# A change to a kernel

A Trainium2 kernel in raw Bass. Each change is traced through the code before it is run; then its result is given, and at the end why.

## The inputs

The reference program's inputs, by name, type and shape:

~~~text
x: float32 [1250, 768]
src: int32 [20000]
dst: int32 [20000]
L0_gnn_W1: float32 [768, 768]
L0_gnn_att_src1: float32 [768]
L0_gnn_att_dst1: float32 [768]
L0_gnn_b1: float32 [768]
L0_gnn_W2: float32 [768, 768]
L0_gnn_att_src2: float32 [768]
L0_gnn_att_dst2: float32 [768]
L0_gnn_b2: float32 [768]
L1_gnn_W1: float32 [768, 2048]
L1_gnn_a1_src: float32 [4, 512]
L1_gnn_a1_dst: float32 [4, 512]
L1_gnn_b1: float32 [2048]
L1_gnn_W2: float32 [2048, 768]
L1_gnn_a2_src: float32 [1, 768]
L1_gnn_a2_dst: float32 [1, 768]
L1_gnn_b2: float32 [768]
~~~

## The kernel

This version passes the check below. Parts that the changes do not touch are left out, as marked.

~~~python
import concourse.bass as bass
from concourse import mybir
from contextlib import ExitStack
N, E, D, HEADS, HID = 1250, 20000, 768, 4, 512
T = 125
NT = N // T
PAIRS = NT // 2
KD = D // 128
KH = HID // 128
HALF = D // 2
CP = 2 * T
CH = 4
# ... lines 13 to 19 left out
NATT = 3 + HEADS
LAST = NATT - 1
def gnn(nc, x, src, dst, W1a, s1a, d1a, b1a, W2a, s2a, d2a, b2a, W1b, s1b, d1b, b1b, W2b, s2b, d2b, b2b, out):
# ... lines 23 to 26 left out
    with ctx:
        def sb(name, shape, dt):
            return ctx.enter_context(nc.sbuf_tensor(name, shape, dt))
        def sem(name):
            return ctx.enter_context(nc.semaphore(name))
        def pair(name):
            return [sem(name + "0"), sem(name + "1")]
# ... lines 34 to 50 left out
        stage = sb("stage", [128, 2, D], f32)
# ... lines 52 to 56 left out
        acol = sb("acol", [128, 3, NT, 2 * HEADS], f32)
        mtile = sb("mtile", [128, 2], f32)
        started = sb("started", [128, 4], f32)
        wct = sb("wct", [128, 2], f32)
        M = sb("M", [128, NT], f32)
        asc = sb("asc", [128, 2, NT], f32)
        pc = sb("pc", [128, 4, 2], f32)
        col = sb("col", [128, 2, 6], f32)
        rstd = sb("rstd", [128, 2, 2], f32)
        expo = sb("expo", [128, 1], f32)
        tab = sb("tab", [1, 3 * NT], i32)
        h0_hi = hb[:, 0:NT * HW0].rearrange("p (s f) -> p s f", f=HW0)
        h0_lo = hb[:, NT * HW0:2 * NT * HW0].rearrange("p (s f) -> p s f", f=HW0)
        h1_hi = hb[:, 0:NT * HW1].rearrange("p (s f) -> p s f", f=HW1)
        h1_lo = hb[:, NT * HW1:2 * NT * HW1].rearrange("p (s f) -> p s f", f=HW1)
        TAIL = 2 * NT * HW1
        WA, WB, WC = KD * (D + 2), KD * (HID + AC), KH * (D + 2)
        w0_hi = wb[:, 0:WA].rearrange("p (k f) -> p k f", f=D + 2)
        w0_lo = wb[:, WA:2 * WA].rearrange("p (k f) -> p k f", f=D + 2)
        w1_hi = wb[:, 0:WB].rearrange("p (k f) -> p k f", f=HID + AC)
        w1_lo = wb[:, WB:2 * WB].rearrange("p (k f) -> p k f", f=HID + AC)
        w2_hi = wb[:, 2 * WB:2 * WB + WC].rearrange("p (k f) -> p k f", f=D + 2)
        w2_lo = hb[:, TAIL:TAIL + WC].rearrange("p (k f) -> p k f", f=D + 2)
        CT3 = CT[:, :].rearrange("p (s d) -> p s d", d=N)
        flatP = P[:, :, :].rearrange("p s d -> p (s d)")
        iota = flatP[:, 0:625].bitcast(f16)
        flat_stage = stage[:, :, :].rearrange("p u f -> p (u f)")
        oh_src = [t.bitcast(f16) for t in (flatP[:, 625:1250], flatP[:, 1250:1875], flat_stage[:, 0:625], flat_stage[:, 625:1250],
                                           brow[:, 0:625])]
        oh_dst = [flat_stage[:, 1250 + 63 * q:1250 + 63 * (q + 1)].bitcast(f16) for q in range(CH)] + [brow[:, 625:688].bitcast(f16)]
        zeros = flatP[:, 2001:2064].bitcast(f16)
        ecol = ring[:, 0, 0:2 * CH * NS].rearrange("p (q c) -> p q c", q=2 * CH)
        edge = ring[:, 1, 0:64]
        selfcol = ring[:, 1, 64:64 + NT]
        C = [arow[:, :], attv[:, :, :].rearrange("p n f -> p (n f)")[:, 0:N]]
        CTw = CT[:, :].bitcast(i32)
        CTf = CT[:, :].bitcast(f32)
        dst_i, src_i = CTw[0:NS, 0:EC], CTw[0:NS, EC:2 * EC]
        dst_f, src_f = CTf[0:NS, 2 * EC:3 * EC], CTf[0:NS, 3 * EC:4 * EC]
        ps_o = ctx.enter_context(nc.psum_tensor("ps_o", [128, 4, 512], f32))
        ps_h2 = ctx.enter_context(nc.psum_tensor("ps_h2", [128, 2, 512], f32))
        ps_t = ctx.enter_context(nc.psum_tensor("ps_t", [128, 512], f32))
        ps_a = ctx.enter_context(nc.psum_tensor("ps_a", [128, 512], f32))
        ps_c = ps_o[:, 0:3, :].rearrange("p b f -> p (b f)")
        ps_ct = [ps_h2[:, 0, :], ps_h2[:, 1, :], ps_t[:, :]]
        s_edges, s_x_const, s_conv, s_const = sem("s_edges"), sem("s_x_const"), sem("s_conv"), sem("s_const")
        s_etr, s_ecol, s_prep, s_tabps, s_tab = sem("s_etr"), sem("s_ecol"), sem("s_prep"), sem("s_tabps"), sem("s_tab")
        s_ltr, s_iota = sem("s_ltr"), sem("s_iota")
        s_oh, s_used, s_self, s_cdone = sem("s_oh"), sem("s_used"), sem("s_self"), sem("s_cdone")
        s_cev, s_mk, s_mst, s_ctr, s_ctev = sem("s_cev"), sem("s_mk"), pair("s_mst"), sem("s_ctr"), sem("s_ctev")
        s_wst, s_att, s_whi, s_wlo, s_wcol, s_wcs, s_hcol, s_w1lo = (pair("s_wst"), sem("s_att"), sem("s_whi"), sem("s_wlo"), sem("s_wcol"),
                                                                 sem("s_wcs"), sem("s_hcol"), sem("s_w1lo"))
        s_nat, s_tr, s_thi, s_tlo, s_tuse = pair("s_nat"), sem("s_tr"), sem("s_thi"), sem("s_tlo"), sem("s_tuse")
        s_oev, s_hhi, s_ones = sem("s_oev"), sem("s_hhi"), sem("s_ones")
        s_ml, s_mx, s_mcol = pair("s_ml"), sem("s_mx"), sem("s_mcol")
# ... lines 112 to 118 stand in the diff
        s_sum, s_mean, s_sq, s_var, s_pow, s_fin, s_xst = (sem("s_sum"), sem("s_mean"), sem("s_sq"), sem("s_var"),
                                                           sem("s_pow"), sem("s_fin"), pair("s_xst"))
        FINAL = (1, LAST)
        def head(j): return j - 2 if 2 <= j < LAST else None
        def h_phase(j): return j not in FINAL
        def hw(j): return HID if head(j) is not None else D
        def ky(j): return KH if head(j) is not None else KD
        def tb(j): return 0 if j == 0 else 2 * NT + 2 * NT * head(j)
        def tg(j): return tb(j) + NT
        def ob(j): return {0: 0, 1: 2 * NT, LAST: 3 * NT + 2 * NT * HEADS}[j] if head(j) is None else 3 * NT + 2 * NT * head(j)
        def og(j): return ob(j) + (NT if h_phase(j) else 0)
        def ahead(j): return j > 2 and j != LAST
        def hh(j): return j * NT
        def h2b(j): return 0 if j == 0 else (1 + head(j)) * NT
        AS = {j: acol[0:T, min(j, 1) if j < 2 else (1 if j < LAST else 2), :, :] for j in range(NATT)}
        AS[0], AS[1] = acol[0:T, 0, :, 0:2], acol[0:T, 0, :, 2:4]
        AS[LAST] = acol[0:T, 2, :, 0:2]
        def as_of(j): return AS[j][:, :, 0 if head(j) is None else 2 * head(j)]
        def ad_of(j): return AS[j][:, :, 1 if head(j) is None else 2 * head(j) + 1]
        events = []
        def event(key, w, n, k0, c0, width, hi=None, lo=None, att=None, raw=None, ring=True):
            prev = events[-1] if events else None
            e = dict(key=key, w=w, n=n, k0=k0, c0=c0, width=width, hi=hi, lo=lo, att=att, raw=raw, ring=ring, prev=prev,
                     first=sum(e["n"] for e in events),
                     att_first=sum(1 for e in events if e["att"]),
                     col_first=sum(2 * e["n"] for e in events if e["att"]),
                     hi_first=sum(e["n"] for e in events if e["hi"] is not None),
                     own_first=sum(e["n"] for e in events if e["att"] and e["hi"] is not None),
                     slot_first=[sum(e["n"] // 2 if e["ring"] else e["n"] * (1 - q) for e in events) for q in range(2)])
            events.append(e)
        RAW1 = 2 * KD
        def att1(g):
            event("W1b_att%d" % g, W1b, KD, 0, HID * g, HID, att=(s1b, d1b, g), raw=lambda c: RAW1 + AC * c + 2 * g)
        event("W1a", W1a, KD, 0, 0, D, w0_hi, w0_lo, (s1a, d1a, None))
        att1(1)
        event("W2a_att", W2a, KD, 0, 0, D, att=(s2a, d2a, None), raw=lambda c: 2 * c)
        att1(2)
        event("W2a", W2a, KD, 0, 0, D, w0_hi, w0_lo)
        att1(3)
        att1(0)
        for g in range(HEADS):
            event("W1b%d" % g, W1b, KD, 0, HID * g, HID, w1_hi, w1_lo)
            event("W2b%d" % g, W2b, KH, KH * g, 0, D, w2_hi, w2_lo, (s2b, d2b, 0), ring=False)
        EV = {e["key"]: e for e in events}
        def done(key): return EV[key]["first"] + EV[key]["n"]
        AT = {("H", 0): ("W1b_att1", "W2a_att", "W1b_att2"), ("G", 0): ("W2a", "W1b_att3", "W1b_att0"), ("G", 1): (None, "W1b0", None)}
        for g in range(HEADS):
            AT["H", 2 + g] = "W2b%d" % g
            if g + 1 < HEADS:
                AT["G", 2 + g] = (None, "W1b%d" % (g + 1), None)
        def weights_at(chunk, phase, j, i, u, points=(0, 1, 2), halves=False):
            at = AT.get((phase, j))
            if isinstance(at, str):
                if 1 in points and (u == 1 or halves) and not (isinstance(i, int) and i == PAIRS - 1):
                    chunk(at, i, None, *((u,) if halves else ()))
# ... lines 174 to 194 left out
        BACK = [stage[0:T, 0, :], stage[0:T, 1, :], attv[0:T, 0, :], attv[0:T, 1, :], nat[0:T, 0, :], nat[0:T, 1, :]]
        def back(t): return ring[0:T, t % 2, :] if t >= NT - 2 else BACK[t % len(BACK)]
        def back_loads(j, t): return (0 if j == 1 else 1 + (t % len(BACK) < NT - 2 - len(BACK))) + t // len(BACK) + 1
        EARLY = 3
# ... lines 199 to 203 left out
            with eng.Fori(1, PAIRS - 1, 1) as i:
                body(i)
            if before_last:
                before_last()
            body(PAIRS - 1)
        def rows(i, u): return bass.ds(i * CP + u * T, T)
        def tile_of(i, u): return bass.ds(2 * i + u, 1)
        block = ctx.enter_context(nc.Block())
        @block.sync
        def _(sp):
            sp.dma_start(dst_i, dst.rearrange("(c e) -> c e", e=EC)).then_inc(s_edges, 16)
            sp.dma_start(src_i, src.rearrange("(c e) -> c e", e=EC)).then_inc(s_edges, 16)
            def chunk(key, h, q):
                ev = EV[key]
                w, c = ev["width"], number(ev, h, q)
                if ev["att"] and isinstance(h, int) and c == 0:
                    vectors(ev)
                g = ev["first"] + c
                if not isinstance(h, int) or not ev["ring"] or (ev["prev"] and not ev["prev"]["ring"]):
                    sp.wait_ge(s_wlo, g)
                elif g >= 2:
                    sp.wait_ge(s_wlo, g - 1)
                rows_ = bass.ds(128 * (ev["k0"] + c), 128)
                sp.dma_start(stage[:, q or 0, 0:w], ev["w"][rows_, ev["c0"]:ev["c0"] + w]).then_inc(s_wst[q or 0], 16)
            def vectors(ev):
                va, vd, g = ev["att"]
                if ev["col_first"]:
                    sp.wait_ge(s_wcol, ev["col_first"])
                for n, v in enumerate((va, vd)):
                    row = v.rearrange("(a f) -> a f", a=1) if g is None else v[g:g + 1, :]
                    w = ev["width"]
                    sp.dma_start(attv[:, n, 0:w], row.broadcast_to([128, w])).then_inc(s_att, 16)
            def bias(j):
                if j:
                    sp.wait_ge(s_oev, og(j - 1) + NT)
                else:
                    sp.wait_ge(s_cdone, NT)
                w = hw(j)
                b = BIAS[j][w * head(j):w * (head(j) + 1)] if head(j) is not None else BIAS[j]
                sp.dma_start(brow[:, 0:w], b.rearrange("(a f) -> a f", a=1).broadcast_to([128, w])).then_inc(s_b, 16)
            def mask_load(j, i, u):
                if not (isinstance(i, int) and j == 0 and i == 0):
                    sp.wait_ge(s_mx, NT * j + 2 * i + u - 1)
                sp.dma_start(mask[0:T, u, :], mask_dram[rows(i, u), :]).then_inc(s_ml[u], 16)
            for c in range(KD):
                chunk("W1a", c // 2, c % 2)
            for t in range(NT):
                sp.wait_ge(s_mk, t + 1)
                sp.dma_start(mask_dram[T * t:T * (t + 1), :], mask[0:T, t % 2, :]).then_inc(s_mst[t % 2], 16)
            for u in range(2):
                sp.wait_ge(s_mst[u], 16 * PAIRS)
            sp.wait_ge(s_ctev, 3 * NT)
            def load_back(j, t):
                sp.wait_ge(s_hst[t % 2], 16 * (hst(j - 1) + t // 2 + 1))
                if t == 0:
                    sp.wait_ge(s_wlo, done("W1b_att0" if j == 1 else "W2b%d" % (HEADS - 1)))
# ... lines 260 to 266 stand in the diff
                if at and not isinstance(at, str) and at[1] and EV[at[1]]["att"]:
                    vectors(EV[at[1]])
            for j in range(NATT):
                def in_h(i):
                    for u in range(2):
                        if ahead(j):
                            mask_load(j, i, u)
                    for u in range(2):
                        weights_at(chunk, "H", j, i, u)
                def in_g(i):
                    for u in range(2):
                        if not ahead(j) and not (isinstance(i, int) and i == PAIRS - 1):
                            mask_load(j, i + 1, u)
                    for u in range(2):
                        weights_at(chunk, "G", j, i, u)
                if h_phase(j):
                    pairs(sp, in_h, lambda: vectors_before_loop("H", j))
                for u in range(2):
                    if not ahead(j):
                        mask_load(j, 0, u)
                if j in FINAL:
                    for t in range(4):
                        load_back(j, t)
                bias(j)
                if j in FINAL:
                    for t in range(4, NT - 2):
                        load_back(j, t)
                pairs(sp, in_g, lambda: vectors_before_loop("G", j))
            for u in range(2):
                sp.wait_ge(s_hst[u], 16 * (1 + HEADS) * PAIRS)
                sp.wait_ge(s_xst[u], 16 * 2 * PAIRS)
        @block.gpsimd
        def _(pool):
            g = nc.gpsimd
            g.memset(ident[:, :], 0.0).then_inc(s_iota, 1)
            g.memset(edge[0:NT, 20:30], 1.0).then_inc(s_iota, 1)
            g.memset(ones[:, :], 1.0)
            g.memset(expo[:, :], -0.5)
            g.memset(zeros[:, :], 0.0)
            g.iota(iota[:, :], pattern=[[1, N]], base=0, channel_multiplier=0, allow_small_or_imprecise_dtypes=True)
            g.iota(selfcol[:, :], pattern=[[T, NT]], base=0, channel_multiplier=1, allow_small_or_imprecise_dtypes=True)
            g.iota(edge[:, 0:NT], pattern=[[T, NT]], base=0, channel_multiplier=0, allow_small_or_imprecise_dtypes=True)
            g.iota(edge[:, 10:11], pattern=[[1, 1]], base=-NS, channel_multiplier=1, allow_small_or_imprecise_dtypes=True)
            g.iota(edge[:, 11:12], pattern=[[1, 1]], base=1, channel_multiplier=1, allow_small_or_imprecise_dtypes=True)
            pool.wait_ge(s_iota, 2)
            g.affine_select(out=ident[:, :], in_=ident[:, :], compare_op=ALU.not_equal, fill=1.0, base=0,
                            pattern=[[-1, 128]], channel_multiplier=1)
            g.affine_select(out=edge[0:NT, 20:30], in_=edge[0:NT, 20:30], compare_op=ALU.is_gt, fill=0.0, base=0,
                            pattern=[[1, NT]], channel_multiplier=-1).then_inc(s_const, 1)
            def load_tile(srcd, j, i, u):
                t = tb(j) + 2 * i + u
                if not (j == 0 and isinstance(i, int) and i == 0):
                    if not (j == 2 and isinstance(i, int) and i == 0):
                        pool.wait_ge(s_tr, 2 * (t - 1))
                pool.dma_start(nat[0:T, u, :], srcd[rows(i, u), :]).then_inc(s_nat[u], 16)
            def p_low(j, i):
                pool.wait_ge(s_phi, NT * j + 2 * i + 2)
                g.tensor_tensor(p_lo[0:T, 1, :, :], P[0:T, :, T:CP], p_hi[0:T, 1, :, :].bitcast(f32), ALU.subtract)\
                    .then_inc(s_plo[1], 1)
            def h2_load(j, i, u):
                pool.wait_ge(s_hst[u], 16 * (hst(j) + i))
                pool.dma_start(ring[0:T, u, :], h2_dram[rows(i, u), :]).then_inc(s_rl[u], 16)
            def h2_store(j, i, u):
                pool.wait_ge(s_h2ev, h2b(j) + 2 * i + u + 1)
                pool.dma_start(h2_dram[rows(i, u), :], ring[0:T, u, :]).then_inc(s_hst[u], 16)
            for u in range(2):
                load_tile(x, 0, 0, u)
            for c in range(KD):
                pool.wait_ge(s_whi, c + 1)
                g.tensor_tensor(w0_lo[:, c, 0:D], stage[:, c % 2, 0:D], w0_hi[:, c, 0:D].bitcast(f32), ALU.subtract).then_inc(s_w1lo, 1)
            for j in range(NATT):
                f = NT * (j == LAST)
                if h_phase(j):
                    pairs(pool, lambda i: [load_tile(x if j == 0 else x1_dram, j, i, u) for u in range(2)
                                           if not (isinstance(i, int) and i == 0)])
                    more = head(j) is not None and head(j) > 0
                    if more:
                        for u in range(2):
                            h2_load(j, 0, u)
                    p_low(j, 0)
                    def step(i):
                        if not (isinstance(i, int) and i == PAIRS - 1):
                            p_low(j, i + 1)
                        for u in range(2):
                            if isinstance(i, int) and i == PAIRS - 1 and ahead(j + 1):
                                load_tile(x1_dram, j + 1, 0, u)
                            h2_store(j, i, u)
                            if more and not (isinstance(i, int) and i == PAIRS - 1):
# ... lines 355 to 363 stand in the diff
                        res_load(0, u)
                    p_low(j, 0)
                    def finish(i):
                        for u in range(2):
                            n = f + 2 * i + u
                            pool.wait_ge(s_var, n + 1)
                            g.tensor_tensor(rstd[0:T, u, 0:1], col[0:T, u, 5:6], expo[0:T, :], ALU.pow).then_inc(s_pow, 1)
                            pool.wait_ge(s_pow, 2 * n + 1)
                            g.tensor_tensor(rstd[0:T, u, 1:2], col[0:T, u, 3:4], rstd[0:T, u, 0:1], ALU.mult).then_inc(s_pow, 1)
                            last = isinstance(i, int) and i == PAIRS - 1
                            if not last:
                                res_load(i + 1, u)
                            elif j == 1 and u == 1:
                                next_block(0)
                            if u == 0 and not last:
                                p_low(j, i + 1)
                            pool.wait_ge(s_fin, n + 1)
                            pool.dma_start((x1_dram if j == 1 else out)[rows(i, u), :], nat[0:T, u, :]).then_inc(s_xst[u], 16)
                    def next_block(u):
                        pool.wait_ge(s_xst[u], 16 * PAIRS)
                        load_tile(x1_dram, 2, 0, u)
                    pairs(pool, finish)
                    if j == 1:
                        next_block(1)
        @block.scalar
        def _(act):
            a = nc.scalar.activation
            def chunk(key, h, q):
                ev = EV[key]
                c = number(ev, h, q)
                if ev["hi"] is None:
                    return
                if isinstance(h, int) and c == 0:
                    free(key)
                act.wait_ge(s_wst[q or 0], 16 * (ev["slot_first"][q or 0] + h + 1))
                o = ev["hi"][:, c, 0:ev["width"]] if isinstance(h, int) else \
                    ev["hi"][:, bass.ds(c, 1), 0:ev["width"]].rearrange("p a f -> p (a f)")
                a(o, stage[:, q or 0, 0:ev["width"]], ACT.Copy).then_inc(s_whi, 1)
            def free(key):
                if w_free(key):
                    act.wait_ge(s_tuse, w_free(key))
                if key == "W2b0":
                    act.wait_ge(s_agg, 2 * NT)
            def free_before_loop(phase, j):
                at = AT.get((phase, j))
                if at and not isinstance(at, str) and at[1] and EV[at[1]]["hi"] is not None:
                    free(at[1])
            def transposed(t, u, K, func, rounds=(0, 1)):
                n = K // 2
                for r in rounds:
                    act.wait_ge(s_tr, 2 * t + r + 1)
                    if r == 0 and not (isinstance(t, int) and t < 2):
                        act.wait_ge(s_tuse, t - 1)
                    a(tr_hi[:, u, n * r:n * (r + 1), :], ps_t[:, 0:n * T].rearrange("p (k n) -> p k n", n=T), func)\
                        .then_inc(s_thi, 1)
            def h_tile(j, i, u):
                t = tb(j) + 2 * i + u
                w = hw(j)
                h = h0_hi if w == D else h1_hi
                act.wait_ge(s_tuse, t + 1)
                if w == D:
                    o = h[0:T, tile_of(i, u), 0:D].rearrange("p a (b f) -> p (a b) f", b=2)
                    a(o, ps_o[0:T, 2 * u:2 * u + 2, 0:HALF], ACT.Copy).then_inc(s_hhi, 1)
                else:
                    o = h[0:T, tile_of(i, u), 0:w].rearrange("p a (b f) -> p (a b) f", b=2)
                    a(o, ps_o[0:T, 2 * u:2 * u + 2, 0:w // 2], ACT.Copy).then_inc(s_hhi, 1)
# ... lines 430 to 443 left out
            def p_high(j, i, u):
                p = NT * j + 2 * i + u
                first = isinstance(i, int) and i == 0
                if u == 0 and first:
# ... lines 448 to 450 left out
                    a(p_hi[0:T, u, 0:PAIRS, :], P[0:T, 0:PAIRS, 0:T], ACT.Copy).then_inc(s_phalf, 1)
# ... lines 452 to 456 left out
            def split_high(j, tiles):
                for t in tiles:
                    if t == 0:
                        act.wait_ge(s_agg, NT * j)
                    if t < NT - 2:
                        act.wait_ge(s_back[t % len(BACK)], 16 * back_loads(j, t))
                    else:
                        act.wait_ge(s_h2ev, h2b(j - 1) + t + 1)
                    a(h0_hi[0:T, t, 0:D], back(t), ACT.Copy).then_inc(s_hhi, 1)
            def normalised(j, i, u):
                f = NT * (j == LAST) + 2 * i + u
                act.wait_ge(s_pow, 2 * f + 2)
                a(nat[0:T, u, :], nat[0:T, u, :], ACT.Identity, scale=rstd[0:T, u, 0:1], bias=rstd[0:T, u, 1:2]).then_inc(s_fin, 1)
            def evac(j, i, u):
                n = NT * j + 2 * i + u
                if j in FINAL:
                    f = NT * (j == LAST) + 2 * i + u
# ... lines 474 to 479 left out
            def aggregate(j):
# ... lines 481 to 487 left out
                def body(i):
                    peeled = isinstance(i, int)
                    more = not (peeled and i == PAIRS - 1)
                    for u, before in ((0, (i - 1, 1)), (1, (i, 0))):
                        has = not (peeled and i == 0 and u == 0)
                        tt = tg(j) + 2 * before[0] + before[1] if j not in FINAL and has else None
                        if j in FINAL:
# ... lines 495 to 527 left out
                if j in FINAL:
                    normalised(j, PAIRS - 1, 0)
                evac(j, PAIRS - 1, 1)
                if j in FINAL:
                    normalised(j, PAIRS - 1, 1)
                if j not in FINAL:
# ... lines 534 to 550 left out
            for j in range(NATT):
# ... lines 552 to 581 left out
                else:
                    split_high(j, range(EARLY))
                    for k in range(3):
                        row(j, k)
                    split_high(j, range(EARLY, NT))
                aggregate(j)
        @block.vector
        def _(dve):
            v = nc.vector
            def chunk(key, h, q, half=None):
# ... lines 592 to 611 left out
                if ev["hi"] is not None and key != "W1a":
                    dve.wait_ge(s_whi, ev["hi_first"] + c + 1)
                    ins = v.tensor_tensor(at(ev["lo"], 0, w), stage[:, u, 0:w], at(ev["hi"], 0, w).bitcast(f32), ALU.subtract)
                if ev["att"]:
# ... lines 616 to 619 left out
                    else:
# ... lines 621 to 624 left out
                        ins = v.tensor_tensor(at(ev["lo"], w, w + 2), wct[:, :], at(ev["hi"], w, w + 2).bitcast(f32), ALU.subtract)
                ins.then_inc(s_wlo, 1)
            def columns(hi, lo, w, raw, n, last, count):
# ... lines 628 to 631 left out
                v.tensor_tensor(lo[:, :, w:w + n], r, hi[:, :, w:w + n].bitcast(f32), ALU.subtract).then_inc(s_hcol, 1)
            def low(t, u, K, relu, rounds=(0, 1)):
                n = K // 2
                for r in rounds:
# ... lines 636 to 639 left out
                    if relu:
                        v.scalar_tensor_tensor(out=o, in0=p, scalar=0.0, in1=h, op0=ALU.max, op1=ALU.subtract)\
                            .then_inc(s_tlo, 1)
                    else:
                        v.tensor_tensor(o, p, h, ALU.subtract).then_inc(s_tlo, 1)
            def h_low(j, i, u):
                w = hw(j)
                dve.wait_ge(s_hhi, hh(j) + 2 * i + u + 1)
                if w == D:
                    def v3(t): return t[0:T, tile_of(i, u), 0:D].rearrange("p a (b f) -> p (a b) f", b=2)
                    v.tensor_tensor(v3(h0_lo), ps_o[0:T, 2 * u:2 * u + 2, 0:HALF], v3(h0_hi).bitcast(f32),
                                    ALU.subtract).then_inc(s_oev, 1)
                else:
                    def v2(t): return t[0:T, tile_of(i, u), 0:w].rearrange("p a (b f) -> p (a b) f", b=2)
                    v.tensor_tensor(v2(h1_lo), ps_o[0:T, 2 * u:2 * u + 2, 0:w // 2], v2(h1_hi).bitcast(f32),
                                    ALU.subtract).then_inc(s_oev, 1)
            def a_cols(j, where, i, u):
                if where == "H":
                    to, c, p = AS[j], (2 if j == 0 else AC), ps_o[0:T, 2 * u + 1, hw(j) // 2:hw(j) // 2 + (2 if j == 0 else AC)]
                else:
                    to, c, p = AS[1 if j == 0 else LAST], 2, ps_h2[0:T, 1, HALF:HALF + 2]
# ... lines 661 to 692 left out
            def pair_cols(j, i):
# ... lines 694 to 707 left out
                v.tensor_tensor(pc[0:T, 2, :], ad, pc[0:T, 1, :], ALU.subtract).then_inc(s_pc, 1)
                v.scalar_tensor_tensor(out=pc[0:T, 3, :], in0=ad, scalar=SLOPE, in1=pc[0:T, 1, :], op0=ALU.mult, op1=ALU.subtract)\
# ... lines 710 to 735 left out
            def p_low(j, i):
                s0 = 0
                if isinstance(i, int) and i == 0:
                    s0 = PAIRS
                    dve.wait_ge(s_phalf, j + 1)
                    v.tensor_tensor(p_lo[0:T, 0, 0:s0, :], P[0:T, 0:s0, 0:T], p_hi[0:T, 0, 0:s0, :].bitcast(f32), ALU.subtract)
                dve.wait_ge(s_phi, NT * j + 2 * i + 1)
                v.tensor_tensor(p_lo[0:T, 0, s0:NT, :], P[0:T, s0:NT, 0:T], p_hi[0:T, 0, s0:NT, :].bitcast(f32), ALU.subtract)\
                    .then_inc(s_plo[0], 1)
            def norm(j, i, u):
# ... lines 746 to 756 left out
                    dve.wait_ge(s_b, 16 * (j + 1))
                if j in FINAL and not (isinstance(i, int) and i == 0 and j == 1):
                    if not (isinstance(i, int) and i == 0):
                        dve.wait_ge(s_xst[u], 16 * (PAIRS * (j == LAST) + i))
                v3 = lambda t: t.rearrange("p (b f) -> p b f", b=2)
                v.scalar_tensor_tensor(out=v3(nat[0:T, u, 0:2 * w]), in0=ps_o[0:T, 2 * u:2 * u + 2, 0:w], scalar=col[0:T, u, 1:2],
                                       in1=v3(brow[0:T, 0:2 * w]), op0=ALU.mult, op1=ALU.add).then_inc(s_oev, 1)
            def split_low(j, tiles):
                if j in FINAL:
                    for t in tiles:
                        dve.wait_ge(s_hhi, hh(j) + t + 1)
                        v.tensor_tensor(h0_lo[0:T, t, 0:D], back(t), h0_hi[0:T, t, 0:D].bitcast(f32), ALU.subtract).then_inc(s_split, 1)
            def stage1(j, i, u):
                norm(j, i, u)
                if j in FINAL:
                    f = NT * (j == LAST) + 2 * i + u
                    dve.wait_ge(s_oev, og(j) + 2 * i + u + 1)
                    dve.wait_ge(s_rl[u], 16 * (rl_final(j) + i + 1))
                    v.scalar_tensor_tensor(out=nat[0:T, u, :], in0=nat[0:T, u, :], scalar=1.0, in1=ring[0:T, u, :],
                                           op0=ALU.mult, op1=ALU.add, accum_out=col[0:T, u, 2:3]).then_inc(s_sum, 1)
                    dve.wait_ge(s_sum, f + 1)
                    v.tensor_scalar(col[0:T, u, 3:4], col[0:T, u, 2:3], -1.0 / D, None, ALU.mult).then_inc(s_mean, 1)
            def stage2(j, i, u):
                if j in FINAL:
                    f = NT * (j == LAST) + 2 * i + u
                    dve.wait_ge(s_sq, f + 1)
                    v.tensor_scalar(col[0:T, u, 5:6], col[0:T, u, 4:5], 1.0 / D, EPS, ALU.mult, ALU.add).then_inc(s_var, 1)
                elif head(j) is not None:
                    e = NT * (j - 2) + 2 * i + u
                    dve.wait_ge(s_eexp, e + 1)
                    v.tensor_scalar(junk[0:T, 0:HID], junk[0:T, 0:HID], 1.0, -1.0, ALU.min, ALU.add).then_inc(s_emin, 1)
                    dve.wait_ge(s_emin, e + 1)
                    v.scalar_tensor_tensor(out=nat[0:T, u, 0:HID], in0=nat[0:T, u, 0:HID], scalar=0.0, in1=junk[0:T, 0:HID],
                                           op0=ALU.max, op1=ALU.add).then_inc(s_y, 1)
            def stage3(j, i, u, rounds=(0, 1)):
                if j not in FINAL:
                    low(tg(j) + 2 * i + u, u, ky(j), j == 0, rounds)
            def stage4(j, i, u):
                if j in FINAL:
                    return
                t = tg(j) + 2 * i + u
                dve.wait_ge(s_tuse, t + 1)
                a_cols(j, "G", i, u)
                if head(j):
                    dve.wait_ge(s_rl[u], 16 * (rl_head(j) + i + 1))
                    r3 = ring[0:T, u, :].rearrange("p (b f) -> p b f", b=2)
                    v.tensor_tensor(r3, r3, ps_h2[0:T, :, 0:HALF], ALU.add).then_inc(s_h2ev, 1)
                else:
                    if not (isinstance(i, int) and i == 0 and j == 0):
                        dve.wait_ge(s_hst[u], 16 * (hst(j) + i))
                    v.tensor_copy(ring[0:T, u, :].rearrange("p (b f) -> p b f", b=2), ps_h2[0:T, :, 0:HALF])\
                        .then_inc(s_h2ev, 1)
            def aggregate(j):
                if not ahead(j):
                    scaled(j)
                    maxes(j, 0, 0)
# ... lines 813 to 827 stand in the diff
                    for u, before, before2 in ((0, (i - 1, 1), (i - 1, 0)), (1, (i, 0), (i - 1, 1))):
                        has = not (peeled and i == 0 and u == 0)
                        if j in FINAL:
                            if u == 0 and more:
                                maxes(j, i + 1, 0)
                                maxes(j, i + 1, 1)
                                pair_cols(j, i + 1)
                                pair_diag(j, i + 1)
                            if has:
                                stage1(j, *before)
                            if not (peeled and i == 0):
                                stage4(j, *before2)
                            if more:
                                args(j, i + 1, u)
                            if has:
                                stage2(j, *before)
                            if more:
                                counts(j, i + 1, u)
                            if u == 1 and more:
                                p_low(j, i + 1)
                            weights_at(chunk, "G", j, i, u)
                            continue
                        if has:
                            stage1(j, *before)
                        if not (peeled and i == 0):
                            stage4(j, *before2)
                        if u == 0 and more and not ahead(j):
                            maxes(j, i + 1, 0)
                        if has:
                            stage2(j, *before)
                        if u == 1 and more:
                            args(j, i + 1, 1)
                        if u == 0 and more:
                            if not ahead(j):
                                maxes(j, i + 1, 1)
                            pair_cols(j, i + 1)
                            pair_diag(j, i + 1)
                            if peeled and ahead(j):
                                maxes(j, PAIRS - 1, 0)
                        weights_at(chunk, "G", j, i, u, (0,))
                        if has:
                            stage3(j, *before, (0,))
                        if u == 1 and more:
                            counts(j, i + 1, 1)
                        if has:
                            stage3(j, *before, (1,))
                        weights_at(chunk, "G", j, i, u, (1,))
                        if j == 0 and peeled and i == 0 and u == 1:
                            columns(w0_hi, w0_lo, D, 0, 2, "W2a", 0)
                        if u == 0 and more:
                            args(j, i + 1, 0)
                            counts(j, i + 1, 0)
                        if u == 1 and more:
                            p_low(j, i + 1)
                            if peeled and ahead(j):
# ... lines 883 to 887 left out
                if j in FINAL:
# ... lines 889 to 891 left out
                if j not in FINAL:
# ... lines 893 to 895 left out
                split_low(j + 1, range(EARLY))
# ... lines 897 to 926 left out
            v.tensor_tensor(ed(16, 17, NT), ed(15, 16, NT), ed(14, 15, NT), ALU.subtract).then_inc(s_prep, 1)
# ... lines 928 to 932 left out
            v.scalar_tensor_tensor(out=tab[0:1, 2 * NT:3 * NT], in0=edge[0:1, 20:30], scalar=float(NS), in1=edge[0:1, 30:40],
                                   op0=ALU.add, op1=ALU.subtract).then_inc(s_tab, 1)
            for c in range(KD):
                chunk("W1a", c // 2, c % 2)
            v.memset(h0_hi[0:T, :, D:D + 2].bitcast(f32), 1.0)
            v.memset(h0_lo[0:T, :, D:D + 2].bitcast(f32), 0.0).then_inc(s_ones, 1)
# ... lines 939 to 962 left out
            for j in range(NATT):
                if h_phase(j):
# ... lines 965 to 975 left out
                    def body(i):
                        for u in range(2):
# ... lines 978 to 989 left out
                                if last and u == 0:
                                    args(j, 0, 0)
                                if last and u == 1:
                                    args(j, 0, 1)
                                    counts(j, 0, 0)
                                    counts(j, 0, 1)
                                h_low(j, i, u)
                            else:
                                dve.wait_ge(s_hhi, hh(j) + 2 * i + u + 1)
                                a_cols(j, "H", i, u)
                                h_low(j, i, u)
                            weights_at(chunk, "H", j, i, u, (2,))
                            if not ahead(j) and last:
                                diag(j, u)
                    pairs(dve, body)
                    if not ahead(j):
                        dve.wait_ge(s_oev, ob(j) + NT)
                        diag(j, 2)
                else:
                    dve.wait_ge(s_h2ev, h2b(j - 1) + NT)
                    for k in range(3):
                        diag(j, k)
                    if j == LAST:
                        dve.wait_ge(s_tuse, 2 * NT + 2 * NT * HEADS)
                        v.memset(h0_hi[0:T, :, D:D + 2].bitcast(f32), 1.0)
                        v.memset(h0_lo[0:T, :, D:D + 2].bitcast(f32), 0.0).then_inc(s_ones, 1)
                aggregate(j)
        @block.tensor
        def _(pe):
            mm = nc.tensor.matmul
            def transposes(t, u, K, ready, r):
                n = K // 2
                if r == 0:
                    ready()
                if not (isinstance(t, int) and t == 0 and r == 0):
                    pe.wait_ge(s_tlo, 2 * t + r)
                else:
                    pe.wait_ge(s_ctev, 3 * NT)
                for k in range(n):
                    kk = n * r + k
                    ins = nc.tensor.transpose(ps_t[:, T * k:T * (k + 1)], nat[0:T, u, 128 * kk:128 * (kk + 1)], ident[0:T, 0:T])
                ins.then_inc(s_tr, 1)
            def product(o, K, u, w_hi, w_lo, parts, between={}):
                for k in range(K):
                    for a_, b_, st, sp_ in ((tr_hi, w_hi, k == 0, False), (tr_hi, w_lo, False, False), (tr_lo, w_hi, False, k == K - 1)):
                        for b, (c0, c1) in enumerate(parts):
                            ins = mm(o[:, b, 0:c1 - c0], a_[:, u, k, :], b_[:, k, c0:c1], start=st, stop=sp_)
                    if k in between:
                        between[k]()
                    if k == K - 1:
                        ins.then_inc(s_tuse, 1)
            def sum_tile(j, i, u, between):
                p, o = NT * j + 2 * i + u, og(j) + 2 * i + u
                w = hw(j) // 2
                h_hi, h_lo = (h0_hi, h0_lo) if hw(j) == D else (h1_hi, h1_lo)
                pe.wait_ge(s_plo[u], PAIRS * j + i + 1)
# ... lines 1046 to 1052 stand in the diff
                    if s == NT - 1:
                        ins.then_inc(s_agg, 1)
                    if s in between:
                        between[s]()
            def row(j, k):
                rr = NROW * j + k
                n = ROUNDS[k][1]
                pe.wait_ge(s_diag, rr + 1)
                if rr >= 2:
                    pe.wait_ge(s_rev, rr - 1)
                if k == 0:
                    if j == 0:
                        pe.wait_ge(s_ctev, 3 * NT)
                    else:
                        pe.wait_ge(s_h2ev, h2b(j - 1) + NT if j != 2 else NT)
                mm(ps_h2[0:T, rr % 2, 0:n * T], ones[0:T, :], flatP[0:T, 500 * k:500 * k + n * T],
                   start=True, stop=True).then_inc(s_row, 1)
            def pair_row(j, i):
                n = PAIRS * j + i
                pe.wait_ge(s_pdiag, n + 1)
                if not (isinstance(i, int) and i == 0 and j == 0):
                    pe.wait_ge(s_prev, n)
                mm(ps_a[0:T, 0:2 * CP], ones[0:T, :], flatP[0:T, 0:2 * CP], start=True, stop=True).then_inc(s_prow, 1)
            def y_ready(j, i, u):
                def f():
                    if head(j) is None:
                        pe.wait_ge(s_oev, og(j) + 2 * i + u + 1)
                    else:
                        pe.wait_ge(s_y, NT * head(j) + 2 * i + u + 1)
                return f
            def next_h(j, i, u, between={}):
                t = tg(j) + 2 * i + u
                pe.wait_ge(s_tlo, 2 * t + 2)
                if isinstance(i, int) and i == 0 and u == 0:
                    pe.wait_ge(s_wlo, done("W2a" if j == 0 else "W2b%d" % head(j)))
                    if j == 0:
                        pe.wait_ge(s_hcol, 2)
                    pe.wait_ge(s_rev, NROW * (j + 1))
                n = h2b(j) + 2 * i + u
                if not (isinstance(i, int) and i == 0 and u == 0 and j == 0):
                    pe.wait_ge(s_h2ev, n)
                hi, lo = (w0_hi, w0_lo) if j == 0 else (w2_hi, w2_lo)
                product(ps_h2[0:T], ky(j), u, hi, lo, ((0, HALF), (HALF, D + 2)), between)
            pe.sem_inc(s_used, CH * NS + CH)
            pe.wait_ge(s_const, 1)
            pe.wait_ge(s_conv, 1)
            for q in range(2 * CH):
                ins = nc.tensor.transpose(ps_t[0:T, NS * q:NS * (q + 1)], (dst_f, src_f)[q // CH][:, T * (q % CH):T * (q % CH + 1)],
                                          ident[0:NS, 0:NS])
            ins.then_inc(s_etr, 1)
            pe.wait_ge(s_prep, 4)
            nc.tensor.transpose(ps_a[0:NT, 0:NS], edge[0:NS, 40:50], ident[0:NS, 0:NS])
            nc.tensor.transpose(ps_a[0:NT, NS:2 * NS], edge[0:NS, 50:60], ident[0:NS, 0:NS]).then_inc(s_ltr, 1)
            pe.wait_ge(s_prep, 8)
            mm(ps_a[0:1, 160:170], edge[0:NT, 14:15], ident[0:NT, 0:NT], start=True, stop=True)
            mm(ps_a[0:1, 170:180], edge[0:NT, 15:16], ident[0:NT, 0:NT], start=True, stop=True)
# ... lines 1109 to 1142 left out
            for j in range(NATT):
# ... lines 1144 to 1193 left out
                pe.wait_ge(s_ones, {0: 1, 1: 1, LAST: 3}.get(j, 2))
                def body(i):
                    peeled = isinstance(i, int)
                    more = not (peeled and i == PAIRS - 1)
                    for u, b in ((0, (i - 1, 1)), (1, (i, 0))):
                        has = j not in FINAL and not (peeled and i == 0 and u == 0)
# ... lines 1200 to 1204 left out
                        if u == 0 and more:
                            between[5 if j in FINAL else 6] = lambda: pair_row(j, i + 1)
# ... lines 1207 to 1210 left out
                if j not in FINAL:
# ... lines 1212 to 1233 left out
~~~

## The check

Each version is built for the chip and then run in the instruction-level simulator with its race detector on. The run must end, and the outputs must be finite and agree with the reference within bounds. A version can fail by a data race, a semaphore race, a deadlock, NaN or inf, wrong values, a read of memory that it has not written, or a refusal by the build. The simulator fills memory that was never written with NaN and refuses most reads of bytes that still belong to an earlier tile.

## Change 1, to the kernel above

~~~diff
--- before.py
+++ after.py
@@ -112,7 +112,7 @@
         s_diag, s_row, s_rev, s_as = sem("s_diag"), sem("s_row"), sem("s_rev"), sem("s_as")
         s_pc, s_pdiag, s_prow, s_prev = sem("s_pc"), sem("s_pdiag"), sem("s_prow"), sem("s_prev")
         s_arg, s_exp, s_p, s_phi, s_plo, s_agg = sem("s_arg"), sem("s_exp"), sem("s_p"), sem("s_phi"), pair("s_plo"), sem("s_agg")
-        s_phalf = sem("s_phalf")
+        s_phalf, s_split2 = sem("s_phalf"), sem("s_split2")
         s_b, s_den, s_rd, s_eexp, s_emin, s_y = sem("s_b"), sem("s_den"), sem("s_rd"), sem("s_eexp"), sem("s_emin"), sem("s_y")
         s_h2ev, s_hst, s_rl, s_split = sem("s_h2ev"), pair("s_hst"), pair("s_rl"), sem("s_split")
         s_back = [sem("s_back%d" % q) for q in range(6)]
@@ -260,7 +260,7 @@
                 if t == 4:
                     sp.wait_ge(s_tr, 2 * (tg(j - 1) + NT))
                 if t >= len(BACK):
-                    sp.wait_ge(s_split, NT * (j == LAST) + t - len(BACK) + 1)
+                    sp.wait_ge(s_split, PAIRS * (j == LAST) + t - len(BACK) + 1)
                 sp.dma_start(back(t), h2_dram[T * t:T * (t + 1), :]).then_inc(s_back[t % len(BACK)], 16)
             def vectors_before_loop(phase, j):
                 at = AT.get((phase, j))
@@ -355,9 +355,13 @@
                                 h2_load(j, i + 1, u)
                     pairs(pool, step)
                 else:
+                    for t in range(PAIRS, NT):
+                        pool.wait_ge(s_hhi, hh(j) + t + 1)
+                        g.tensor_tensor(h0_lo[0:T, t, 0:D], back(t), h0_hi[0:T, t, 0:D].bitcast(f32), ALU.subtract)\
+                            .then_inc(s_split2, 1)
                     def res_load(i, u):
                         if isinstance(i, int) and i == 0:
-                            pool.wait_ge(s_split, f + NT)
+                            pool.wait_ge(s_split2, f // 2 + PAIRS)
                             pool.wait_ge(s_hst[u], 16 * (hst(j - 1) + PAIRS))
                         pool.dma_start(ring[0:T, u, :], (x if j == 1 else x1_dram)[rows(i, u), :]).then_inc(s_rl[u], 16)
                     for u in range(2):
@@ -813,15 +817,13 @@
                     maxes(j, 0, 1)
                     pair_cols(j, 0)
                     pair_diag(j, 0)
-                    split_low(j, range(EARLY, 5))
+                    split_low(j, range(EARLY, PAIRS))
                     args(j, 0, 0)
                     args(j, 0, 1)
                     counts(j, 0, 0)
                 if not ahead(j):
                     counts(j, 0, 1)
-                split_low(j, range(5, NT - 3))
                 p_low(j, 0)
-                split_low(j, range(NT - 3, NT))
                 def body(i):
                     peeled = isinstance(i, int)
                     more = not (peeled and i == PAIRS - 1)
@@ -1046,7 +1048,7 @@
                 pe.wait_ge(s_oev, o - 1)
                 for s in range(NT):
                     if j in FINAL and u == 0 and isinstance(i, int) and i == 0:
-                        pe.wait_ge(s_split, NT * (j == LAST) + s + 1)
+                        pe.wait_ge(s_split if s < PAIRS else s_split2, PAIRS * (j == LAST) + s % PAIRS + 1)
                     for a_, b_, st, sp_ in ((p_hi, h_hi, s == 0, False), (p_hi, h_lo, False, False), (p_lo, h_hi, False, s == NT - 1)):
                         for b, (c0, c1) in enumerate(((0, w), (w, 2 * w + 2))):
                             ins = mm(ps_o[0:T, 2 * u + b, 0:c1 - c0], a_[0:T, u, s, :], b_[0:T, s, c0:c1], start=st, stop=sp_)
~~~

### Trace

1. The hunks in order.
 - Semaphores: `s_split2` is added.
 - SP `load_back`: the reuse wait for t >= 6 becomes `PAIRS * (j == LAST) + t - 5` on `s_split`. It guards `BACK[0]` and `BACK[1]`, which are the two `stage` slots.
 - GpSimd, FINAL phases: a new loop over tiles 5..9 waits `s_hhi`, reads `back(t)` and `h0_hi`, writes `h0_lo`, and increments `s_split2`. `res_load` now waits `s_split2`.
 - Vector `aggregate`: `split_low` covers tiles 3 and 4; the calls for 5..9 are removed.
 - PE `sum_tile`: the per-s wait takes `s_split` for s < 5 and `s_split2` otherwise.

2. Counts. NT = 10, PAIRS = 5, EARLY = 3, LAST = 6. Vector increments `s_split` for tiles 0..2 at the end of the earlier aggregate and 3..4 in this one. That is 5 per FINAL phase: 5 after j=1, 10 after j=6. GpSimd increments `s_split2` 5 per phase. PE for j=1: s=0 waits 1, s=4 waits 5, s=5 waits `s_split2` >= 1, s=9 waits 5. For j=6 the values run 6..10 on each. `res_load` waits `f // 2 + PAIRS`: 5 for j=1, 10 for j=6. All agree, and each semaphore has one incrementing engine, so no wait can be met by mixed increments.

3. `load_back` reuse. t=6 waits `s_split` >= 1 (j=1) or 6 (j=6), which is tile 0 done in `BACK[0]`. t=7 waits 2 or 7, tile 1 in `BACK[1]`. Vector's read follows ScalarE's through `s_hhi`, so both earlier readers are done. Tiles 0 and 1 stay on Vector, so the wait names the right engine.

4. Deadlock? GpSimd tile 5 needs `s_hhi` >= 16 for j=1. ScalarE needs the loads, and of the splits SP tiles 6 and 7 need only Vector tiles 0 and 1, done at the end of `aggregate(0)`. Tiles 8 and 9 come from `ring` after `s_h2ev`. GpSimd's own earlier work ends with `h2_store` for j=0, waiting on `s_h2ev`, independent of tiles 5 to 9 of phase 1. Nothing before tile 9 on GpSimd waits for `s_split2`. No cycle shows in the printed lines.

5. Operand legality. All three operands are SBUF, and GpSimd already does the same subtraction with `w0_lo`. The Trainium skill's PSUM page bars GpSimd from PSUM only; none is touched. Each new read of `h0_hi` and `back(t)` follows ScalarE's increment of `s_hhi` for that tile, which itself follows the load or `s_h2ev`.

6. Does GpSimd write `h0_lo` while old data there is in use? In LAST, `w2_lo` starts at TAIL in `hb` and can lie under `h0_lo` tiles. Vector had its own `s_tuse` wait before its later splits; GpSimd's new loop waits only for `s_hhi`. ScalarE runs `row(j, k)` between `split_high(j, range(EARLY))` and `split_high(j, range(EARLY, NT))`. PE's `row` comes after `pe.wait_ge(s_h2ev, h2b(j - 1) + NT ...)`, thus after all products using `w2_lo`. ScalarE's `row` body is left out; as the evacuation of `s_row` it would carry that order into `s_hhi` for tiles 3 and up. Old aggregate readers are covered by `act.wait_ge(s_agg, NT * j)`. The ones/zeros memsets are in columns D:D+2, outside 0:D.

7. Overwrites of sources after GpSimd's reads: `ring` and `nat`. Tiles 8 and 9 are in `ring`; `res_load` waits all of `s_split2`, so that closes. Tile 5 is in `nat[0:T, 1, :]`, overwritten by Vector's `norm`. That reads `ps_o`, produced by `sum_tile`, whose first tile waits for all five `s_split2` counts before `s_agg`. The wait inside `norm` is left out, but the value it consumes exists only after `s_agg`. This closes on the data flow.

8. Overwrites of `stage`. Tiles 6 and 7 sit in `stage[:, 0]` and `stage[:, 1]`. For j=1, `AT["G", 1] = (None, "W1b0", None)`, so SP loads W1b0 chunks into `stage` in this phase. What orders chunk 0 after GpSimd's read of tile 6?
 - The chunk's wait is `sp.wait_ge(s_wlo, g)`. Seven events of 6 chunks precede W1b0, so g = 42 for c=0. `load_back` at t=0 already waited `done("W1b_att0")` = 42. This gives nothing about the splits.
 - `weights_at`'s ring branch is left out, but `vectors_before_loop` and `free_before_loop` handle `at[1]` ahead of the Fori, and 6 chunks fit i=1..3 times two. So the first chunk is taken to be at i=1.
 - In `in_g(1)` SP first does `mask_load(1, 2, u)`, waiting `s_mx` >= 10+4+u-1 = 13 and 14. Those are Vector's `maxes(1, 1, 0)` and `maxes(1, 1, 1)`, the opening calls of body(0).

9. In the earlier code these maxes came after every `split_low` on Vector, so `s_mx` = 13 meant tiles 6 and 7 had been read. Now Vector has tiles 3 and 4, `args`, `counts`, `p_low(1, 0)`, then these maxes. `p_low` on Vector waits `s_phalf` and `s_phi`, ScalarE's. ScalarE does finish `split_high` before this, but that only enables GpSimd's reads; it does not show that they ended. PE's wait on `s_split2` reaches Vector through `s_agg`, first needed by `stage1(1, 0, 0)` in body(0) at u=1, after both maxes.

10. Other paths from GpSimd to SP? GpSimd's `p_low(1, 0)` increments `s_plo[1]` after the splits. A wait on it belongs before P is overwritten, by `pair_diag` or `args`; both stand after the two maxes. The body of `maxes` is left out, so a wait there on `s_plo` cannot be excluded. `bias(1)` waits `s_oev` of phase 0. The SP waits `s_split` 1 and 2 cover tiles 0 and 1 only. No printed edge covers tile 6.

11. Extent. Chunk 1 into `stage[:, 1]` waits `s_wlo` >= 43, given by Vector's chunk 0 in body(1), after `s_agg` was consumed in body(0); tile 7 is safe. The exposed pair is the DMA of W1b0 chunk 0 into `stage[:, 0, 0:512]` against GpSimd's read of `back(6)`, `stage[0:T, 0, :]`. LAST has no AT entry for G, so phase 6 is free of it.

12. Counts, deadlock and operands hold. What remains is one lost ordering: removing tile 6 from Vector also removed what `s_mx` had implied to SP. Forecast: a reported race on `stage` slot 0 in phase 1, unless the unseen body of `maxes` waits for GpSimd.

Verdict before the run: it fails with a data race (chance of passing: 30 in 100).

### Result

The version failed with a data race.

~~~text
RaceCondition: Single-core race (core 0)
WRITE(stage) without proper synchronization with prior op READ(stage) which is Pool instruction #50, but this WRITE is only synchronized with Pool instructions through #44. The current op is SDMA packets on HWDGE queue of SP (qSPDynamicHW) engines 0,1,2,3,4,5,6,7,8,9,10,11,12,13,14,15 (#92 on engine 0).
Prior Instruction I-864 :  PL TensorTensor wait:S[s_hhi]>=17 out=[dt.float32r@hb_set+12320:[[15400, 125], [1, 768]]] in=[dt.float32@stage_set:[[1536, 125], [1, 768]], dt.float32@hb_set+4620:[[15400, 125], [1, 768]]] op=AluOpType.subtract  update:S[s_split2]++1
Current Instruction I-324 :  SP DMACopy out=[dt.float32@stage_set:[[1536, 128], [1, 512]], R64[SP_bcreg0_lo:SP_bcreg0_hi]] in=[dt.float32@in_L1_gnn_W1_set:R[SP_tmp_322][[2048, 128], [1, 512]], R64[SP_bcreg0_lo:SP_bcreg0_hi]] queue=qSPDynamicHW mode=Copy oob_is_err=True cce_op=AluOpType.bypass single_packet=False ant_dge_precooked=True  update:S[s_wst0]+=16
~~~

## Trying a fix

Steps 8 to 11 found it: I-864 (`s_hhi` >= 17) is GpSimd's tile-6 read of `stage` slot 0; I-324 is SP's W1b0 load (`s_wst0`). SP needs its own wait on `s_split2`; 3 counts cover tiles 5 to 7, hence both slots.

~~~diff
--- before.py
+++ after.py
@@ -292,4 +292,5 @@
                     for t in range(4, NT - 2):
                         load_back(j, t)
+                    sp.wait_ge(s_split2, PAIRS * (j == LAST) + 3)
                 pairs(sp, in_g, lambda: vectors_before_loop("G", j))
             for u in range(2):
~~~

The wait stands before every W1b0 chunk and orders SP after the GpSimd reads of both `stage` slots. All loads that tiles 5 to 7 need are issued before it, and the splits need no later mask, so no cycle shows. The counts are 3 and 8, of 5 and 10. The remaining risk is a later race that the first stop hid, in `nat`, `ring` or `h0_lo`; the printed chains through `s_agg` and `s_row` speak against it. Chance of passing: 85 in 100.

The patched version passed the check.

The run confirms one repair: the wait cures the reported race, and nothing it hid showed; the version was not run on a chip. The wait adds more order than needed: phase 6 loads no weights in G, and `in_g(0)`'s mask loads now wait too. A wait for 2 in `vectors_before_loop`, phase 1 only, would be narrower. It was not run: it leaves tile 7 to the order of step 11, which rests on `norm`'s left-out wait, and its place rests on the left-out start of `pairs`. "printed chains through `s_agg` and `s_row`" is too strong: ScalarE's `row` and `norm`'s wait are left out.

## Why change 1 failed

By the Trainium skill's page Trainium Architecture — The Big Picture, engines synchronize only through semaphores. Before the change, `split_low(j, range(5, NT - 3))` stood on Vector ahead of `maxes(1, 1, 0)` and `maxes(1, 1, 1)`, so the mask wait carried the read's order to SP. On a chip the DMA could overwrite part of tile 6's rows in `stage` before or while GpSimd reads them; that was not run. The ordering rule comes from that page, the pair from the message.

The trace in hindsight. The forecast was right, by the real cause. Steps 8 and 9 decided it, and they hold. Step 8 took the first chunk to be at i=1 with `weights_at`'s ring branch left out; the register-addressed DMA in the message fits a loop trip. Step 10 left open a wait inside the unseen `maxes`; the result shows that no such wait covered the pair. Step 6 rested on the left-out `row` body of ScalarE and step 7 on `norm`'s left-out wait; the message does not test either, though the patched version keeps both arrangements and passed. The trace named no second fault, and the run showed none.

To carry over. When a read of a buffer moves to another engine, list every later write into that buffer, by an engine or a DMA, and check whether its waits covered the read only through the old engine's program order; SP's `s_mx` wait did so here.
